# A change to a kernel

A Trainium2 kernel in raw Bass. Each change is traced through the code before it is run; then its result is given, and at the end why.

## The inputs

From the reference program:

~~~python
kernel_name = 'mk_conv_seq_d4_conv_nchw64_r4_4caf64'
~~~

The reference program's inputs, by name, type and shape:

~~~text
x: float32 [8, 16, 64, 64]
L0_conv_gn_w: float32 [16]
L0_conv_gn_b: float32 [16]
L0_conv_gate_w: float32 [16, 16]
L0_conv_gate_b: float32 [16]
L0_conv_upd_w: float32 [16, 16]
L0_conv_upd_b: float32 [16]
L1_conv_w1: float32 [96, 16]
L1_conv_g1: float32 [96]
L1_conv_b1: float32 [96]
L1_conv_m1: float32 [96]
L1_conv_v1: float32 [96]
L1_conv_wd: float32 [96, 1, 3, 3]
L1_conv_g2: float32 [96]
L1_conv_b2: float32 [96]
L1_conv_m2: float32 [96]
L1_conv_v2: float32 [96]
L1_conv_we: float32 [8, 16, 96]
L1_conv_g3: float32 [16]
L1_conv_b3: float32 [16]
L1_conv_m3: float32 [16]
L1_conv_v3: float32 [16]
L1_conv_wr: float32 [8, 16]
L1_conv_br: float32 [8]
L2_conv_w1: float32 [16, 16, 3, 3]
L2_conv_b1: float32 [16]
L2_conv_ow1: float32 [18, 16, 3, 3]
L2_conv_ob1: float32 [18]
L2_conv_g1: float32 [16]
L2_conv_be1: float32 [16]
L2_conv_w2: float32 [16, 16, 3, 3]
L2_conv_b2: float32 [16]
L2_conv_ow2: float32 [18, 16, 3, 3]
L2_conv_ob2: float32 [18]
L2_conv_g2: float32 [16]
L2_conv_be2: float32 [16]
L3_conv_centers1: float32 [16, 144]
L3_conv_gamma1: float32 [16]
L3_conv_beta1: float32 [16]
L3_conv_centers2: float32 [16, 144]
L3_conv_gamma2: float32 [16]
L3_conv_beta2: float32 [16]
~~~

## The kernel

This version passes the check below. Parts that the changes do not touch are left out, as marked.

~~~python
from contextlib import ExitStack
import numpy as np
import concourse.bass as bass
from concourse import mybir
F32 = mybir.dt.float32
I32 = mybir.dt.int32
BF16 = mybir.dt.bfloat16
ALU = mybir.AluOpType
ACT = mybir.ActivationFunctionType
AX = mybir.AxisListType
P = 128
B, C, H, W = 8, 16, 64, 64
N = H * W
CH = 512
NCH = N // CH
PIECE = N // 4
CR = CH // W
HID, NT = 96, B * 96 // P
Q = 32
NG3 = HID // Q
NGRP = B * NG3
E = 8
K = 9
PW = W + 2
# ... lines 25 to 33 left out
WB = [11, 11, 10]
NU = len(WB)
# ... lines 36 to 41 left out
TW = 22
# ... lines 43 to 49 left out
CHUNKS = [(8 * c + 1 if c else 0, min(8 * c + 9, H)) for c in range(NCHUNK)]
# ... lines 51 to 54 left out
REACH = 67
SPAN = REACH + 1
NG = 5
VEC = {}
for name, width in [("gn_w", 1), ("gn_b", 1), ("gate_b", 1), ("upd_b", 1), ("g3", 1), ("b3", 1), ("m3", 1),
# ... lines 60 to 79 stand in the diff
                    ("blkhot", BLK), ("steps", 2 * SPAN + 1), ("rows", BR), ("columns", W), ("ident_q", Q), ("ramp", W),
                    ("minus_q", 1), ("image4", 4), ("limit", 1), ("minus_limit", 1), ("mid", 1)]:
    CONST[name] = (sum(w for _, w in CONST.values()), width)
NCONST = sum(w for _, w in CONST.values())
def constants():
    c = np.zeros((P, NCONST), np.float32)
    p = np.arange(P)
    def put(name, value):
        o, w = CONST[name]
        c[:, o:o + w] = value
    put("ident", p[:, None] == p[None, :])
    put("same_image", p[:, None] // C == p[None, :] // C)
    put("same_channel", p[:, None] % C == p[None, :] % C)
    put("same_pair", p[:, None] // 2 == p[None, :] // 2)
    put("blkhot", p[:, None] % BLK == np.arange(BLK)[None, :])
# ... lines 95 to 112 left out
def build(nc, x, const, entries, vectors, weights, offset_weights, hidden_weights, out):
    with ExitStack() as ctx:
        SIZE = 53200
        arena = ctx.enter_context(nc.sbuf_tensor("arena", [P, SIZE], F32))
        taken = [0]
        def place(width, at=None):
            if at is None:
                at = taken[0]
                taken[0] += width
            assert at + width <= SIZE, (at, width)
            return at
        def ap(at, dims, p0=0, pn=P):
            return bass.AP(arena, at + p0 * SIZE, [[SIZE, pn]] + [list(d) for d in dims])
        def cols(at, n, p0=0, pn=P):
            return ap(at, [[1, n]], p0, pn)
        CON = place(NCONST)
        VE = place(NVEC)
        WR = place(NWREP)
        def con(name, i=0, n=None):
            o, w = CONST[name]
            return cols(CON + o + i, w if n is None else n)
# ... lines 134 to 151 stand in the diff
        assert 2 * K * Q <= (2 + NT) * P and K * 64 <= NGRP * Q and 2 * K * Q + K * 64 <= NT * K * Q
        BIG = taken[0]
        T_HID = [place(N) for _ in range(NT)]
        T_PAD = [place(PADN) for _ in range(4)]
        XIN = place(N)
        INS = ER * W
        GS = ER * TW
        RING = 3
# ... lines 160 to 162 left out
        assert (NB - 1) % 3 == 0
        G = IN_AT[2] + INK
        YA = G + RING * 3 * GS
        XA = YA + N
# ... lines 167 to 188 left out
        def ps(bank, off, n, pn=P):
            return psum[0:pn, bank, off:off + n]
# ... lines 191 to 194 left out
        def ap_ps(bank, dims, off=0):
            return bass.AP(psum, bank * CH + off, [[8 * CH, P]] + [list(d) for d in dims])
        def sem(name):
            return ctx.enter_context(nc.semaphore(name))
# ... lines 199 to 201 left out
        s_v, s_a = sem("vector_chain"), sem("scalar_chain")
        s_stat, s_grp, s_var, s_std, s_coef = (sem("stats_ready"), sem("group_sums_ready"), sem("variance_ready"),
                                               sem("deviation_ready"), sem("coefficients_ready"))
        s_w0, s_hw, s_wo = sem("gate_weights_ready"), sem("hidden_weights_loaded"), sem("out_weights_ready")
        s_xr0, s_xr1 = [sem("pair_0_spread_0"), sem("pair_0_spread_1")], [sem("pair_1_spread_0"), sem("pair_1_spread_1")]
        s_xr2, s_xr3 = sem("pair_2_spread"), sem("pair_3_spread")
        s_dvd = sem("depthwise_halves_by_vector")
        s_woz = sem("out_weights_cleared")
        s_lz, s_gb, s_lb = sem("scan_resets_written"), sem("layer0_biases_ready"), sem("layer0_bias_products_ready")
        s_gate, s_upd = sem("gate_products_ready"), sem("update_products_ready")
# ... lines 212 to 218 stand in the diff
        s_c1 = sem("hidden_products_ready")
        s_relu = sem("hidden_chunks_written")
        s_clip = sem("hidden_halves_clipped")
        s_dw, s_dwa = sem("depthwise_products_ready"), sem("depthwise_relu_written")
        s_diag = sem("diagonals_ready")
# ... lines 224 to 228 left out
        s_ob = sem("offset_bias_ready")
# ... lines 230 to 256 left out
        HALF = N // 2
        HALF_ROWS = H // 2 + 2
        def dw_bank(step):
            return 0 if (len(TENSOR_HALVES) - 1 - step) % 2 == 0 else 4
        def blocks_before(step):
            return 2 + sum(len(blocks) for blocks in BLOCKS[:step])
# ... lines 263 to 273 stand in the diff
        NBV = 2 * NT + 1 + NG3
        BV = small(NBV)
        BT2 = small(NT)
        S3, B3 = small(1), small(1)
        WDS = small(NT * K)
        XS = small(1)
        FM = small(4 * 4 * 8)
        FMAX = small(8)
        OB = small(2)
        OBQ = small(4)
        COUNT = small(1)
        ENTRY = small(6)
        LAST = small(1)
        C2 = small(2)
        T0, T1, T2, T3, T4, T5 = T_HID
# ... lines 289 to 350 left out
        def _(sp):
# ... lines 352 to 355 left out
            sp.dma_start(cols(CON, NCONST), const).then_inc(s_const, 16)
            sp.dma_start(cols(VE, NVEC), vectors).then_inc(s_vec, 16)
            sp.dma_start(cols(WR, NWREP), weights).then_inc(s_wrep, 16)
            sp.dma_start(cols(W_HID, NT * P), hidden_weights).then_inc(s_hw, 16)
            sp.wait_ge(s_padz, 1)
            for first in (0, W + HALO):
                for r in range(2):
                    sp.dma_start(bass.AP(xt_d.tensor, (r * XQ + first) * 4 * H * C, [[H * C, 4 * HALO], [1, H * C]]),
                                 cols(T_PAD[3], H * C, 0, 4 * HALO)).then_inc(s_zp, 16)
            for pair in (0, 2):
                for ch in range(NCH):
                    sp.wait_ge(s_xsum, ch + 1)
                    sp.dma_start(cols(spread_pair(pair, ch // 4), CH, Q * (ch % 4), Q),
                                 cols(XIN + ch * CH, CH, Q * pair, Q)
                                 ).then_inc(s_xr0[ch // 4] if pair == 0 else s_xr2, 16)
# ... lines 371 to 378 left out
            def arrange_batch(L, n):
                sp.wait_ge(s_ds[min(SLOTS * n + SLOTS, H - 1) // BLK], 64 * (L + 1))
# ... lines 381 to 384 left out
                def taps(ky, at, step, row, rows):
                    for axis in range(2):
                        sp.dma_start(bass.AP(batch_d.tensor, (2 * n * ER + axis * in_rows(n)) * W + at,
                                             [[2 * NB * INS, B], [step, 3], [1, rows * W]]),
                                     bass.AP(off_d.tensor, (axis * B * KP + 3 * (ky + 1)) * N + row * W,
                                             [[KP * N, B], [N, 3], [1, rows * W]])).then_inc(s_ar[n % 4], 16)
# ... lines 391 to 403 left out
            sp.wait_ge(s_c1, NCH * NT)
# ... lines 405 to 436 left out
        def _(dve):
            v = nc.vector
            count = [0]
            def link(ins):
                count[0] += 1
                ins.then_inc(s_v, 1)
                dve.wait_ge(s_v, count[0])
# ... lines 444 to 464 left out
            for ch in range(NCH):
                if ch % 2 == 0:
                    dve.wait_ge(s_x[ch // 2], 16)
                ins = chunk_stats(XIN, ch)
            link(ins)
            channel_stats()
            dve.wait_ge(s_vec, 16)
            v.tensor_scalar(cols(BV, NT), vec("v1", 0, NT), EPS, None, ALU.add)
            v.tensor_scalar(cols(BV + NT, NT), vec("v2", 0, NT), EPS, None, ALU.add)
# ... lines 474 to 479 stand in the diff
                return v.tensor_tensor(ap(at, [[width, B], [1, width]]),
                                       ap(WR + WREP[name][0], [[0, B], [1, width]]),
                                       ap(CON + o, [[C, B], [0, width]]), ALU.mult)
            by_image(W_GATE, "gate", C).then_inc(s_w0, 1)
            by_image(W_UPD, "upd", C).then_inc(s_w0, 1)
            norm_coefficients(0, 2, vec("gn_w"), vec("gn_b"))
            dve.wait_ge(s_coef, 1)
            dve.wait_ge(s_w0, 2)
            v.tensor_scalar(cols(W_GATE_X, P), cols(W_GATE, P), cols(NC_, 1), None, ALU.mult).then_inc(s_w0, 1)
            v.tensor_scalar(cols(W_UPD_X, P), cols(W_UPD, P), cols(NC_, 1), None, ALU.mult).then_inc(s_w0, 1)
            dve.wait_ge(s_lb, 1)
            v.tensor_tensor(cols(UB, 1), ps(7, 1, 1), vec("upd_b"), ALU.add)
            link(v.tensor_tensor(cols(GB, 1), ps(7, 0, 1), vec("gate_b"), ALU.add))
# ... lines 493 to 498 left out
            link(v.tensor_tensor(cols(B2Q + NG3, NG3), cols(SD2, NG3), vec("g2q", 0, NG3), ALU.mult))
# ... lines 500 to 504 left out
            link(v.tensor_tensor(cols(B2Q, NG3), vec("b2q", 0, NG3), cols(B2Q, NG3), ALU.subtract))
# ... lines 506 to 508 left out
            v.tensor_tensor(ap(WDS, [[K, NT], [1, K]]), ap(VE + VEC["wd"][0], [[K, NT], [1, K]]),
                            ap(BN + 2 * NT, [[1, NT], [0, K]]), ALU.mult).then_inc(s_bnc, 1)
            dve.wait_ge(s_gb, 1)
            dve.wait_ge(s_lz, 1)
            for ch in range(NCH):
                at = ch * CH
                dve.wait_ge(s_g_act, ch + 1)
                dve.wait_ge(s_upd, ch + 1)
                v.scalar_tensor_tensor(cols(T0 + at, CH), ps(4 + ch % 4, 0, CH), cols(UB, 1), cols(T3 + at, CH),
                                       ALU.add, ALU.mult).then_inc(s_blend, 1)
                dve.wait_ge(s_blend, ch + 1)
                link(v.tensor_tensor_scan(cols(T4 + at, CH), cols(T1 + at, CH), cols(T0 + at, CH), 0.0, ALU.mult,
                                          ALU.add))
                ins = v.tensor_tensor(ap(T5 + ch * CR, [[1, CR], [H, W]]), ap(T3 + at, [[W, CR], [1, W]]),
                                      ap(T4 + at, [[W, CR], [1, W]]), ALU.mult)
            link(ins)
# ... lines 525 to 545 stand in the diff
                part = cols(T_PAD[t % 4] + first * PW, (end - first) * PW)
                v.tensor_scalar(part, part, 6.0, None, ALU.min).then_inc(s_clip, 1)
            def clip_depthwise(step):
                t, half = TENSOR_HALVES[step]
                dve.wait_ge(s_dwa, 4 * step + 4)
                part = cols(T_HID[t] + half * HALF, HALF)
                v.tensor_scalar(part, part, 6.0, None, ALU.min).then_inc(s_hid, 1)
            def depthwise(t, half, first, end):
                if first == 0:
                    dve.wait_ge(s_clip, 2 * t + 2)
                acc = ap(T_HID[t] + half * HALF, [[W, H // 2], [1, W]])
                for k in range(first, end):
                    tap = ap(T_PAD[t % 4] + (half * H // 2 + k // 3) * PW + k % 3, [[PW, H // 2], [1, W]])
                    weight = cols(WDS + t * K + k, 1)
                    if k == 0:
                        link(v.tensor_scalar(acc, tap, weight, cols(BT2 + t, 1), ALU.mult, ALU.add))
                    else:
                        link(v.scalar_tensor_tensor(acc, tap, weight, acc, ALU.mult, ALU.add))
                if end == K:
# ... lines 565 to 634 stand in the diff
            v.memset(ap(XA + 3 * XW - 2, [[XW, H], [1, 4]]), 0.0)
            link(v.memset(cols(XA + (H + 2) * XW + 2, XN - (H + 2) * XW - 2), 0.0))
            for ch in range(NCH):
                dve.wait_ge(s_projn, ch + 1)
                v.tensor_tensor(xa_rows(ch), ap(PROJ + (ch % 2) * CH, [[W, CR], [1, W]]),
                                ap(XIN + ch * CH, [[W, CR], [1, W]]), ALU.add).then_inc(s_xa, 1)
            def copy_columns(L, g_):
                dve.wait_ge(s_tp, 8 * L + g_ + 1)
                v.tensor_copy(ap(XT + 4 * g_ * C, [[C, 4], [H // 2 * C, B], [1, C]]),
                              ap_ps(g_, [[P, 4], [C, B], [1, C]])).then_inc(s_xtv, 1)
            def bound_offsets(L, m):
# ... lines 646 to 651 left out
                v.tensor_tensor(ap(d1, [[W, 4 * 8], [1, W]], 0, 64), ap(d1, [[W, 4 * 8], [1, W]], 0, 64),
                                ap(CON + CONST["ramp"][0], [[0, 4 * 8], [1, W]], 0, 64), ALU.add).then_inc(s_d1, 1)
            def reach(L, m):
# ... lines 655 to 657 left out
                if m == 3:
                    dve.wait_ge(s_red, 4 * (L + 1))
                    v.tensor_reduce(cols(FMAX, 8), ap(FM, [[1, 8], [8, 16]]), AX.X, ALU.max).then_inc(s_am, 1)
            def batch(L, n):
# ... lines 662 to 665 left out
                for u in range(NU):
                    unit = NU * n + u
                    part = lambda at: ap(at + u * TW, [[W, rows], [1, 2 * WB[u]]])
                    term = lambda d: ap(g_at(unit, d), [[TW, rows], [1, 2 * WB[u]]])
                    dve.wait_ge(s_nd, UNITS * L + unit + 1)
                    v.scalar_tensor_tensor(term(0), term(0), 0.0, part(tx), ALU.min, ALU.mult)
                    v.scalar_tensor_tensor(term(1), term(1), 1.0, part(tx), ALU.subtract, ALU.mult)
                    v.scalar_tensor_tensor(term(2), part(ty), 0.0, part(tx), ALU.min, ALU.mult).then_inc(s_g, 1)
                    if u == 1 and 1 <= n < NB - 1:
                        spread_windows(L, n + 1)
            def spread_windows(L, n):
                c, parts = window_rows(n)
                dve.wait_ge(s_zc[c % 2], 64 * (NCHUNK // 2 * L + c // 2 + 1))
                dve.wait_ge(s_un, UNITS * L + NU * max(n - 1, 0))
                for a, b in parts:
                    for i in range(2):
                        ins = spread_part(v, c, a, b, i)
                ins.then_inc(s_zv, 1)
# ... lines 684 to 700 left out
            def far_block(L):
# ... lines 702 to 727 left out
                v.tensor_tensor(ap(FW, [[C, B], [1, C]]),
                                ap(WR + WREP[f"cw{L}"][0] + kx * C + ky * (3 * C), [[0, B], [1, C]]),
                                ap(CON + CONST["same_image"][0], [[C, B], [0, C]]), ALU.mult).then_inc(s_rw, 1)
# ... lines 731 to 887 left out
        def _(act):
# ... lines 889 to 896 left out
            a.activation(cols(ROUT, 1), con("mid"), ACT.Sigmoid)
            act.wait_ge(s_gb, 1)
            for ch in range(NCH):
                act.wait_ge(s_gate, ch + 1)
                a.activation(cols(T3 + ch * CH, CH), ps(ch % 4, 0, CH), ACT.Sigmoid, bias=cols(GBN, 1), scale=-1.0)
                a.activation(ap(T1 + ch * CH + 1, [[W, CR], [1, W - 1]]), ap_ps(ch % 4, [[W, CR], [1, W - 1]], 1),
                             ACT.Sigmoid, bias=cols(GB, 1)).then_inc(s_g_act, 1)
            act.wait_ge(s_g_act, NCH)
            for ch in range(NCH):
                first = max(ch * CR, 1)
                many = ch * CR + CR - first
                ins = a.activation(ap(T2 + first, [[1, many], [H, W]]), ap(T3 + first * W, [[W, many], [1, W]]),
# ... lines 909 to 914 stand in the diff
                    act.wait_ge(s_zp, 64)
                if t >= 4:
                    act.wait_ge(s_dw, 4 + 4 * max(step for step, part in enumerate(TENSOR_HALVES) if part[0] == t - 4))
                    act.wait_ge(s_dvd, sum(part[0] <= t - 4 for part in VECTOR_HALVES))
                for i in range(4):
                    ch = 4 * half + i
                    act.wait_ge(s_c1, NCH * t + ch + 1)
                    a.activation(pad_rows(T_PAD[t % 4], ch * CR + 1, 1), ap_ps(bank + i, [[W, CR], [1, W]]),
                                 ACT.Relu, bias=cols(BN + NT + t, 1), scale=cols(BN + t, 1)).then_inc(s_relu, 1)
            def depthwise_relu(step):
# ... lines 925 to 940 stand in the diff
            for ch in range(NCH):
                act.wait_ge(s_proj, ch + 1)
                if ch >= 2:
                    act.wait_ge(s_xa, ch - 1)
                a.activation(cols(PROJ + (ch % 2) * CH, CH), ps((ch + 4) % 8, 0, CH), ACT.Identity, bias=cols(B3, 1),
                             scale=cols(S3, 1)).then_inc(s_projn, 1)
            def copy_columns(L, g_):
                act.wait_ge(s_tp, 8 * L + g_ + 1)
                a.activation(ap(XT + 4 * g_ * C, [[C, 4], [H // 2 * C, B], [1, C]]),
                             ap_ps(g_, [[P, 4], [C, B], [1, C]]), ACT.Copy).then_inc(s_xta, 1)
            def copy_offsets(L, m):
# ... lines 952 to 954 left out
                for i in range(4):
                    act.wait_ge(s_cv, 16 * L + 4 * m + i + 1)
                    a.activation(cols(RAW + m % 2 * NATS + i * CH, CH), ps(conv_bank(m) + i, 0, CH), ACT.Identity,
                                 bias=cols(OB + L, 1)).then_inc(s_cve, 1)
            def spread_windows(L, n):
                c, parts = window_rows(n)
                act.wait_ge(s_zc[c % 2], 64 * (NCHUNK // 2 * L + c // 2 + 1))
                act.wait_ge(s_un, UNITS * L + NU * max(n - 1, 0))
                for a, b in parts:
                    for i in (2, 3):
                        ins = nc.scalar.activation(*spread_views(c, a, b, i), ACT.Copy, scale=con("image4", i, 1))
                ins.then_inc(s_za, 1)
            def distances(L, n):
                act.wait_ge(s_in[n % 3], in_count(L, n))
                tx = cols(in_at(n, 0), in_rows(n) * W)
                a.activation(tx, tx, ACT.Abs, bias=con("minus_q")).then_inc(s_u, 1)
            def y_terms(L, unit):
                n, u = divmod(unit, NU)
                if unit >= RING:
                    act.wait_ge(s_un, UNITS * L + unit - RING + 1)
                part = ap(in_at(n, 1) + u * TW, [[W, in_rows(n)], [1, 2 * WB[u]]])
                term = lambda d: ap(g_at(unit, d), [[TW, in_rows(n)], [1, 2 * WB[u]]])
                a.activation(term(0), part, ACT.Copy, scale=-1.0)
                a.activation(term(1), part, ACT.Abs).then_inc(s_nd, 1)
            def copy_samples(L, unit):
                n, u = divmod(unit, NU)
                w, bank = WB[u], unit % 2 * 2
                act.wait_ge(s_un, UNITS * L + unit + 1)
# ... lines 983 to 992 left out
            def copy_rows(L, j):
# ... lines 994 to 996 left out
                for s in range(2):
                    for own, new in row_parts(4 + 2 * (j % 2) + s, s, rho, y, min(GR * j + GR + 1, H) - y):
                        ins = a.activation(own, new, ACT.Copy)
                ins.then_inc(s_yc, 1)
            act.wait_ge(s_ob, 1)
            for L in range(2):
                act.wait_ge(s_xa, NCH * (L + 1))
                copy_offsets(L, 0)
                for g_ in (0, 2, 4, 6):
                    copy_columns(L, g_)
# ... lines 1007 to 1017 stand in the diff
                act.wait_ge(s_xs[1], 64 * (L + 1))
                for unit in range(UNITS):
                    if unit == 2 * NU:
                        for m in range(4):
                            act.wait_ge(s_ds[m], 64 * (L + 1))
                        act.wait_ge(s_red, 4 * (L + 1))
                    copy_samples(L, unit)
                    n, u = divmod(unit, NU)
                    if unit + RING < UNITS:
                        y_terms(L, unit + RING)
                    if u == NU - 1 and n + 2 < NB:
                        distances(L, n + 2)
                        spread_windows(L, n + 2)
# ... lines 1031 to 1035 left out
                for ch in range(NCH):
                    a.activation(cols(YA + ch * CH, CH), cols(YA + ch * CH, CH), ACT.Relu, bias=cols(NC_ + 1, 1),
                                 scale=cols(NC_, 1)).then_inc(s_nrm, 1)
            for L in range(2):
# ... lines 1040 to 1059 left out
                if L == 0:
                    act.wait_ge(s_cz, 1)
                    for i in range(4):
                        a.activation(ap(XP3 + i * PAIRN + PW + 1, [[PW, REGION], [1, W]]),
                                     ap(D3 + 2 * i * CH, [[W, REGION], [1, W]]), ACT.Relu, bias=cols(NC_ + 1, 1),
                                     scale=cols(NC_, 1)).then_inc(s_x3, 1)
                else:
                    for ch in range(NCH):
                        act.wait_ge(s_fin, ch + 1)
                        a.activation(cols(OUT3 + ch * CH, CH), cols(D3 + ch * CH, CH), ACT.Relu,
                                     bias=cols(NC_ + 1, 1)).then_inc(s_res, 1)
        @block.tensor
        def _(pe):
            t_ = nc.tensor
            def group_sums(n, mask):
                pe.wait_ge(s_stat, n + 1)
                t_.matmul(ps(0, 0, 2), con(mask), cols(MV, 2), start=True, stop=True).then_inc(s_grp, 1)
# ... lines 1077 to 1081 left out
            t_.matmul(ps(7, 1, 1), cols(W_UPD, P), cols(NC_ + 1, 1), start=True, stop=True).then_inc(s_lb, 1)
            pe.wait_ge(s_w0, 4)
            for ch in range(NCH):
# ... lines 1085 to 1092 left out
                t_.matmul(ps(4 + ch % 4, 0, CH), cols(W_UPD_X, P), cols(XIN + ch * CH, CH), start=True,
                          stop=True).then_inc(s_upd, 1)
# ... lines 1095 to 1097 left out
            def first_hidden():
                for ch in range(NCH):
                    pe.wait_ge(s_xsum, ch + 1)
                    t_.matmul(ps(dw_bank(ch // 4) + ch % 4, 0, CH), cols(W_HID, P), cols(XIN + ch * CH, CH), start=True,
                              stop=True).then_inc(s_c1, 1)
            def hidden(t, half, bank):
# ... lines 1104 to 1110 left out
                for i in range(4):
                    for j in range(4):
                        pair = (4 * t + j) // (2 * NG3)
                        ins = t_.matmul(ps_q(j, bank + i), cols(W_HID + t * P + Q * j, Q, Q * i, Q),
                                        cols(spread_pair(pair, half), CH, Q * i, Q), start=True, stop=True)
# ... lines 1116 to 1122 stand in the diff
                    pe.wait_ge(s_dwa, 4 * (step - 1))
                if step >= 1:
                    pe.wait_ge(s_relu, 4 * blocks_before(step))
                pe.wait_ge(s_clip, 2 * t + half + 1)
                pending = list(BLOCKS[step])
                for k in range(K):
                    if k == FIRST_TAP:
                        if step >= 1:
# ... lines 1131 to 1139 stand in the diff
                            row = (4 * half + j) * CR + k // 3
                            ins = t_.matmul(ps_q(j, dw_bank(step) + i), cols(W_DIAG + (t * K + k) * Q, Q, Q * i, Q),
                                            ap(T_PAD[t % 4] + row * PW + k % 3, [[PW, CR], [1, W]], Q * i, Q),
                                            start=(k == 0), stop=(k == K - 1))
                            if k == K - 1 and j == 3:
                                ins.then_inc(s_dw, 1)
            def project(half):
                mine = [[n for n in range(2 * NG3 * pair, 2 * NG3 * (pair + 1)) if (n // 4, half) not in VECTOR_HALVES]
                        for pair in range(4)]
                wide = [(part, t, pair) for part, (t, pair, half_) in enumerate(WIDE) if half_ == half]
                for m in range(2 * NG3):
                    for j in range(4):
                        for pair in range(4):
                            n = 2 * NG3 * pair + m
                            if n not in mine[pair]:
                                continue
# ... lines 1156 to 1165 stand in the diff
                            ins = t_.matmul(ps_q(pair, 4 * (1 - half) + j), cols(W_WIDE + part * Q, Q),
                                            cols(T_HID[t] + half * HALF + j * CH, CH), start=False, stop=True)
                        ins.then_inc(s_proj, 1)
            first_hidden()
            pe.wait_ge(s_diag, NT)
            for step in range(len(TENSOR_HALVES)):
                depthwise(step)
            pe.wait_ge(s_wo, 1)
            for half in range(2):
                pe.wait_ge(s_hid, 1 + max(step for step, part in enumerate(TENSOR_HALVES) if part[1] == half))
# ... lines 1176 to 1178 left out
            for L in range(2):
# ... lines 1180 to 1198 left out
                def sample(unit):
                    n, u = divmod(unit, NU)
                    w, bank = WB[u], unit % 2 * 2
                    pe.wait_ge(s_g, UNITS * L + unit + 1)
# ... lines 1203 to 1205 left out
                    if unit >= 2:
                        pe.wait_ge(s_se, UNITS * L + unit - 1)
# ... lines 1208 to 1225 left out
                def contract(j, first=0, end=K):
# ... lines 1227 to 1232 left out
                    for k in range(first, end):
                        for r in range(2):
                            for s in range(2):
                                bank = 4 + 2 * (j % 2) + s
# ... lines 1237 to 1271 left out
                def far_block():
# ... lines 1273 to 1275 left out
                    for ax in range(2):
                        axis = 1 - ax
# ... lines 1278 to 1286 left out
                    t_.matmul(ps(1, 0, BPX), cols(FW, P), cols(FACC, BPX), start=True, stop=True).then_inc(s_rp, 1)
# ... lines 1288 to 1328 left out
            for L in range(2):
# ... lines 1330 to 1338 left out
                group_sums(3 + L, "same_channel")
        @block.gpsimd
        def _(pool):
            g = nc.gpsimd
            g.memset(ap(T1, [[W, H]]), 0.0)
            g.memset(ap(T2, [[H, W]]), 0.0).then_inc(s_lz, 1)
            for buf in T_PAD:
                whole = H * C // PW + 1 if buf == T_PAD[3] else 1
                g.memset(cols(buf, whole * PW + 1), 0.0)
                g.memset(ap(buf + (whole + 1) * PW - 1, [[PW, H - whole], [1, 2]]), 0.0)
                ins = g.memset(cols(buf + (PW - 1) * PW - 1, PW + 1), 0.0)
# ... lines 1350 to 1355 stand in the diff
                pool.wait_ge(s_xta, 4 * L + groups[0])
                pool.wait_ge(s_xtv, 4 * L + groups[1])
                for half in range(2):
                    for r in range(2):
                        g.dma_start(bass.AP(xt_d.tensor, ((r * XQ + HALO) * 4 * H + half * H // 2 + first) * C,
                                             [[4 * H * C, W], [H * C, 4], [1, (end - first) * C]]),
                                     ap(XT + r * 4 * H // 2 * C + first * C, [[H // 2 * C, 4], [1, (end - first) * C]],
                                        64 * half, 64)).then_inc(s_xs[part], 16)
            def load_windows(L, c):
# ... lines 1365 to 1370 left out
                for r in range(2):
                    for blk, many in ((0, NBK - 1), (NBK - 1, 1)):
                        g.dma_start(ap(ZC + c % 2 * ZCS + blk * ZCB, [[ZCB, many], [1, (end - first) * C]], 64 * r, 64),
                                     bass.AP(xt_d.tensor, ((r * XQ + X0[blk]) * 4 * H + first) * C,
                                             [[H * C, 4 * QW], [X0[1] * 4 * H * C, many], [1, (end - first) * C]])
# ... lines 1376 to 1384 left out
                                            [[0, QW // 2], [2 * NB * INS, 4], [1, 2 * in_rows(n) * W]])
                                    ).then_inc(s_in[n % 3], 16)
            for pair in (1, 3):
                for ch in range(NCH):
                    pool.wait_ge(s_xsum, ch + 1)
# ... lines 1390 to 1395 stand in the diff
                store_columns(L, 1)
                load_windows(L, 0)
                load_batch(L, 0)
                load_windows(L, 1)
                load_batch(L, 1)
# ... lines 1401 to 1408 left out
def layout(i):
    f = lambda a: np.ascontiguousarray(np.asarray(a), dtype=np.float32)
# ... lines 1411 to 1413 left out
    def vec(name, value):
        o, w = VEC[name]
        vectors[:, o:o + w] = value.reshape(P, w)
    def wrep(name, value):
        o, w = WREP[name]
        weights[:, o:o + w] = value.reshape(P, w)
    per_channel = lambda a: np.tile(f(a), B)
    for name, key in [("gn_w", "L0_conv_gn_w"), ("gn_b", "L0_conv_gn_b"), ("gate_b", "L0_conv_gate_b"),
# ... lines 1422 to 1425 left out
                      ("beta1", "L3_conv_beta2")]:
        vec(name, per_channel(i[key]))
    by_tile = lambda a: np.tile(f(a), (B,) + (1,) * (f(a).ndim - 1)).reshape(NT, P, -1).transpose(1, 0, 2)
    for name in ("g1", "b1", "m1", "v1", "g2", "b2", "m2", "v2"):
        vec(name, by_tile(i["L1_conv_" + name]))
# ... lines 1431 to 1437 stand in the diff
        ob[1, :, :, :K] = f(i[f"L2_conv_ob{n + 1}"]).reshape(K, 2)[:, 0]
        vec(f"ob{n}", ob)
# ... lines 1440 to 1448 stand in the diff
        w = f(i[f"L2_conv_w{n + 1}"]).reshape(C, C, K)
        samp = offset_weights[n, :, 2 * K * Q:].reshape(2, 4, C, K, 4, C)
        for axis in range(2):
            for b in range(2):
                conv[:, b, :, axis, :, b, :K] = ow[:, 1 - axis].transpose(1, 2, 0)
        for b in range(4):
            samp[:, b, :, :, b, :] = w.transpose(1, 2, 0)
        wrep(f"cw{n}", per_image(w.transpose(1, 2, 0).reshape(C, -1)))
        cen = f(i[f"L3_conv_centers{n + 1}"])
        wrep(f"dt{n}", per_image(cen.reshape(C, C, K).transpose(1, 2, 0).reshape(C, -1)))
        wrep(f"cn{n}", per_image(cen))
    w1 = f(i["L1_conv_w1"])
    hidden_weights = np.zeros((P, NT, 4, Q), np.float32)
    for t in range(NT):
# ... lines 1463 to 1480 left out
~~~

## The check

Each version is built for the chip and then run in the instruction-level simulator with its race detector on. The run must end, and the outputs must be finite and agree with the reference within bounds. A version can fail by a data race, a semaphore race, a deadlock, NaN or inf, wrong values, a read of memory that it has not written, or a refusal by the build. The simulator fills memory that was never written with NaN and refuses most reads of bytes that still belong to an earlier tile.

## Change 1, to the kernel above

~~~diff
--- before.py
+++ after.py
@@ -60,20 +60,20 @@
                     ("v3", 1), ("dg0", 1), ("dbe0", 1), ("db0", 1), ("dg1", 1), ("dbe1", 1), ("db1", 1),
                     ("gamma0", 1), ("beta0", 1), ("gamma1", 1), ("beta1", 1),
                     ("g1", NT), ("b1", NT), ("m1", NT), ("v1", NT), ("g2", NT), ("b2", NT), ("m2", NT),
-                    ("v2", NT), ("wd", NT * K), ("br", E), ("ob0", 1), ("ob1", 1), ("g2q", NG3), ("b2q", NG3),
+                    ("v2", NT), ("wd", NT * K), ("br", 1), ("ob0", 1), ("ob1", 1), ("g2q", NG3), ("b2q", NG3),
                     ("m2q", NG3), ("v2q", NG3)]:
     VEC[name] = (sum(w for _, w in VEC.values()), width)
 NVEC = sum(w for _, w in VEC.values())
 WREP = {}
-for name, width in [("gate", C), ("upd", C), ("wr", E),
+for name, width in [("gate", C), ("upd", C), ("wr", P),
                     ("cw0", K * C), ("cw1", K * C), ("dt0", K * C),
                     ("dt1", K * C), ("cn0", K * C), ("cn1", K * C), ("we", NG3 * E * C)]:
     WREP[name] = (sum(w for _, w in WREP.values()), width)
 NWREP = sum(w for _, w in WREP.values())
-TENSOR_HALVES = ((0, 0), (0, 1), (1, 0), (2, 0), (2, 1), (3, 0), (4, 0), (5, 0), (4, 1))
-VECTOR_HALVES = ((1, 1), (3, 1), (5, 1))
-BLOCKS = (((1, 0), (1, 1)), ((2, 0), (2, 1)), ((3, 0),), ((3, 1),), ((4, 0),), ((4, 1), (5, 0)), ((5, 1),), (), ())
-ROUTE_STEP = 2
+TENSOR_HALVES = ((0, 0), (1, 0), (1, 1), (2, 0), (3, 0), (4, 0), (4, 1), (5, 0), (5, 1))
+VECTOR_HALVES = ((0, 1), (2, 1), (3, 1))
+BLOCKS = (((1, 0), (1, 1)), ((2, 0), (2, 1)), ((3, 0), (3, 1)), ((4, 0), (4, 1)), ((5, 0), (5, 1)), (), (), (), ())
+ROUTE_STEP, MIX_STEP = 7, 8
 FIRST_TAP, SECOND_TAP = 3, 6
 CONST = {}
 for name, width in [("ident", P), ("same_image", P), ("same_channel", P), ("same_pair", P),
@@ -134,18 +134,18 @@
         def vec(name, i=0, n=1, pn=P):
             o, _ = VEC[name]
             return cols(VE + o + i, n, 0, pn)
-        SMALL = place(800)
+        SMALL = place(720)
         small_at = [SMALL]
         def small(n):
             small_at[0] += n
-            assert small_at[0] <= SMALL + 800
+            assert small_at[0] <= SMALL + 720
             return small_at[0] - n
         MATS = place(2 * P + NT * P + NGRP * Q + NT * K * Q)
         W_GATE, W_UPD, W_HID = MATS, MATS + P, MATS + 2 * P
         W_OUT = W_HID + NT * P
         W_WIDE = place(4 * Q)
         W_DIAG = W_OUT + NGRP * Q
-        W_XS, W_WR = W_GATE, W_UPD
+        W_XS, W_MIX = W_GATE, W_UPD
         W_GATE_X, W_UPD_X = W_DIAG, W_DIAG + P
         W_CONV = [MATS, W_DIAG]
         W_S64 = [W_OUT, W_DIAG + 2 * K * Q]
@@ -212,7 +212,8 @@
         s_g_act, s_blend = sem("gate_chunks_ready"), sem("update_chunks_ready")
         s_xsum, s_pool_w, s_route, s_rsig = (sem("layer0_ready"), sem("pooled_weights_ready"),
                                              sem("routing_logits_ready"), sem("routing_ready"))
-        s_rl = sem("routing_biased")
+        s_mixw, s_mix, s_wide = (sem("routing_spread_over_channels"), sem("mixed_weights_ready"),
+                                 sem("wide_weights_ready"))
         s_bn, s_bnstd = sem("bn_variance_ready"), sem("bn_deviation_ready")
         s_bnc = sem("bn_coefficients_ready")
         s_padz = sem("hidden_padding_cleared")
@@ -263,11 +264,12 @@
         XR = T_HID[4]
         WIDE = [(t, pair, half) for t, half in VECTOR_HALVES for pair in range(4)
                 if any(n // (2 * NG3) == pair for n in range(4 * t, 4 * t + 4))]
-        assert len(WIDE) == 4
+        assert len(WIDE) <= 4
         def spread_pair(pair, half):
             return XR + (2 * pair + half) * CH
         STAT, MV, GV, NC_ = small(6 * NCH), small(4), small(4), small(4)
-        ROUT, ROUTL = small(B * E), small(B * E)
+        ROUT = small(max(B, C))
+        XSP = small(NCH)
         BN = small(3 * NT)
         B2Q = small(2 * NG3)
         GB, GBN, UB = small(1), small(1), small(1)
@@ -474,6 +476,14 @@
             v.tensor_scalar(cols(BV + 2 * NT + 1, NG3), vec("v2q", 0, NG3), EPS, None, ALU.add)
             v.tensor_scalar(cols(BV + 2 * NT, 1), vec("v3"), EPS, None, ALU.add).then_inc(s_bn, 1)
             dve.wait_ge(s_const, 16)
+            for L in range(2):
+                ins = v.tensor_tensor(cols(OB + L, 1), vec(f"ob{L}"), con("mid"), ALU.add)
+            v.memset(cols(OBQ, 4), 0.0)
+            link(ins)
+            for axis in range(2):
+                ins = v.tensor_scalar(cols(OBQ + 2 * axis, 2, 64 * axis, 64), cols(OB, 2, 64 * axis, 64), 0.25, None,
+                                      ALU.mult)
+            ins.then_inc(s_ob, 1)
             dve.wait_ge(s_wrep, 16)
             def by_image(at, name, width):
                 o, _ = CONST["same_image"]
@@ -525,21 +535,9 @@
             dve.wait_ge(s_a, 1)
             link(v.tensor_tensor_scan(cols(T1, N), cols(T2, N), cols(T5, N), 0.0, ALU.mult, ALU.add))
             for ch in range(NCH):
-                v.tensor_tensor(ap(XIN + ch * CH, [[W, CR], [1, W]]), ap(XIN + ch * CH, [[W, CR], [1, W]]),
-                                ap(T1 + ch * CR, [[1, CR], [H, W]]), ALU.add).then_inc(s_xsum, 1)
-            dve.wait_ge(s_bnc, 1)
-            for L in range(2):
-                ins = v.tensor_tensor(cols(OB + L, 1), vec(f"ob{L}"), con("mid"), ALU.add)
-            link(ins)
-            link(v.memset(cols(OBQ, 4), 0.0))
-            for axis in range(2):
-                ins = v.tensor_scalar(cols(OBQ + 2 * axis, 2, 64 * axis, 64), cols(OB, 2, 64 * axis, 64), 0.25, None,
-                                      ALU.mult)
-            ins.then_inc(s_ob, 1)
-            for t in range(NT):
-                v.tensor_tensor(ap(W_DIAG + t * K * Q, [[Q, K], [1, Q]]),
-                                ap(CON + CONST["ident_q"][0], [[0, K], [1, Q]]),
-                                ap(WDS + t * K, [[1, K], [0, Q]]), ALU.mult).then_inc(s_diag, 1)
+                v.tensor_tensor_reduce(ap(XIN + ch * CH, [[W, CR], [1, W]]), ap(XIN + ch * CH, [[W, CR], [1, W]]),
+                                       ap(T1 + ch * CR, [[1, CR], [H, W]]), 1.0, 0.0, ALU.add, ALU.add,
+                                       cols(XSP + ch, 1)).then_inc(s_xsum, 1)
             def clip_hidden(t, half):
                 first, end = (0, HALF_ROWS) if half == 0 else (HALF_ROWS, PW)
                 dve.wait_ge(s_relu, NCH * t + (5 if half == 0 else NCH))
@@ -565,70 +563,48 @@
                     v.tensor_scalar(acc, acc, 0.0, 6.0, ALU.max, ALU.min).then_inc(s_dvd, 1)
             def pool_channels():
                 dve.wait_ge(s_xsum, NCH)
-                link(v.tensor_reduce(cols(XS, 1), cols(XIN, N), AX.X, ALU.add))
-                v.tensor_tensor(ap(W_WR, [[E, B], [1, E]]), ap(WR + WREP["wr"][0], [[0, B], [1, E]]),
-                                ap(CON + CONST["same_image"][0], [[C, B], [0, E]]), ALU.mult)
-                v.tensor_copy(cols(W_XS, P), ap(XS, [[0, P]])).then_inc(s_pool_w, 1)
-            def bias_route():
-                dve.wait_ge(s_route, 1)
-                v.scalar_tensor_tensor(ap(ROUTL, [[E, B], [1, E]]),
-                                       ap_ps(dw_bank(ROUTE_STEP + 1), [[E, B], [1, E]]), 1.0 / N,
-                                       ap(VE + VEC["br"][0], [[0, B], [1, E]]), ALU.mult, ALU.add).then_inc(s_rl, 1)
-            def mix_experts():
+                link(v.tensor_reduce(cols(XS, 1), cols(XSP, NCH), AX.X, ALU.add))
+                v.tensor_scalar(cols(W_XS, B), ap(CON + CONST["same_image"][0], [[C, B]]), cols(XS, 1), None,
+                                ALU.mult).then_inc(s_pool_w, 1)
+            def spread_routing():
                 dve.wait_ge(s_rsig, 1)
-                mixed = T_HID[5]
-                for g_ in range(NG3):
-                    ins = v.tensor_tensor(ap(mixed + g_ * B * E * C, [[E * C, B], [C, E], [1, C]]),
-                                          ap(WR + WREP["we"][0] + g_ * E * C, [[0, B], [C, E], [1, C]]),
-                                          ap(ROUT, [[E, B], [1, E], [0, C]]), ALU.mult)
-                link(ins)
-                dve.wait_ge(s_woz, 1)
-                for g_ in range(NG3):
-                    for odd in range(2):
-                        ins = v.tensor_reduce(ap(W_OUT + (NG3 * odd + g_) * Q + odd * C, [[2 * NG3 * Q, B // 2], [1, C]]),
-                                              ap(mixed + (g_ * B + odd) * E * C, [[2 * E * C, B // 2], [1, C], [C, E]]),
-                                              AX.X, ALU.add)
-                link(ins)
-                for part, n in [(part, n) for part, (t, pair, _) in enumerate(WIDE) for n in range(4 * t, 4 * t + 4)
-                                if n // (2 * NG3) == pair]:
-                    ins = v.tensor_copy(cols(W_WIDE + part * Q, Q, Q * (n % 4), Q), cols(W_OUT + n * Q, Q, Q * (n % 4), Q))
-                ins.then_inc(s_wo, 1)
+                v.tensor_tensor(ap(W_MIX, [[C, B], [1, C]]), ap(CON + CONST["same_channel"][0], [[0, B], [1, C]]),
+                                ap(ROUT, [[1, B], [0, C]]), ALU.mult).then_inc(s_mixw, 1)
             clip_hidden(0, 0)
             clip_hidden(0, 1)
             pool_channels()
+            depthwise(0, 1, 0, 3)
             clip_hidden(1, 0)
+            depthwise(0, 1, 3, 4)
             clip_hidden(1, 1)
-            depthwise(1, 1, 0, 2)
             clip_depthwise(0)
-            depthwise(1, 1, 2, 4)
+            depthwise(0, 1, 4, 8)
             clip_hidden(2, 0)
-            depthwise(1, 1, 4, 6)
+            depthwise(0, 1, 8, K)
+            clip_depthwise(1)
             clip_hidden(2, 1)
-            bias_route()
-            depthwise(1, 1, 6, 8)
-            clip_depthwise(1)
-            depthwise(1, 1, 8, K)
+            depthwise(2, 1, 0, 3)
+            clip_depthwise(2)
             clip_hidden(3, 0)
-            mix_experts()
-            clip_depthwise(2)
+            depthwise(2, 1, 3, 5)
             clip_hidden(3, 1)
+            depthwise(2, 1, 5, 6)
+            clip_depthwise(3)
+            clip_hidden(4, 0)
+            depthwise(2, 1, 6, 8)
+            clip_hidden(4, 1)
+            depthwise(2, 1, 8, K)
+            clip_depthwise(4)
+            clip_hidden(5, 0)
             depthwise(3, 1, 0, 2)
-            clip_depthwise(3)
+            clip_hidden(5, 1)
             depthwise(3, 1, 2, 4)
-            clip_hidden(4, 0)
-            depthwise(3, 1, 4, 6)
-            clip_depthwise(4)
-            depthwise(3, 1, 6, 8)
-            clip_hidden(4, 1)
-            depthwise(3, 1, 8, K)
-            clip_hidden(5, 0)
             clip_depthwise(5)
-            clip_hidden(5, 1)
-            depthwise(5, 1, 0, 3)
+            depthwise(3, 1, 4, 7)
             clip_depthwise(6)
-            depthwise(5, 1, 3, 7)
+            depthwise(3, 1, 7, K)
             clip_depthwise(7)
-            depthwise(5, 1, 7, K)
+            spread_routing()
             clip_depthwise(8)
             dve.wait_ge(s_dw, 4 * len(TENSOR_HALVES))
             v.memset(cols(XA, 2 * XW + 2), 0.0)
@@ -909,6 +885,12 @@
                                    ACT.Identity, bias=1.0, scale=-1.0)
             ins.then_inc(s_a, 1)
             act.wait_ge(s_bnc, 1)
+            act.wait_ge(s_upd, NCH)
+            for t in range(NT):
+                for k in range(K):
+                    ins = a.activation(cols(W_DIAG + (t * K + k) * Q, Q), con("ident_q"), ACT.Copy,
+                                       scale=cols(WDS + t * K + k, 1))
+                ins.then_inc(s_diag, 1)
             act.wait_ge(s_padz, 1)
             def hidden(t, half, bank):
                 if t == 3:
@@ -925,16 +907,23 @@
                 t, half = TENSOR_HALVES[step]
                 for i in range(4):
                     act.wait_ge(s_dw, 4 * step + i + 1)
-                    if t == NT - 1:
-                        act.wait_ge(s_wo, 1)
                     a.activation(cols(T_HID[t] + half * HALF + i * CH, CH), ps(dw_bank(step) + i, 0, CH), ACT.Relu,
                                  bias=cols(B2Q + (4 * t + i) % NG3, 1)).then_inc(s_dwa, 1)
             hidden(0, 0, dw_bank(0))
             hidden(0, 1, dw_bank(1))
             for step in range(len(TENSOR_HALVES)):
                 if step == ROUTE_STEP:
-                    act.wait_ge(s_rl, 1)
-                    a.activation(cols(ROUT, B * E), cols(ROUTL, B * E), ACT.Sigmoid).then_inc(s_rsig, 1)
+                    act.wait_ge(s_route, 1)
+                    a.activation(cols(ROUT, B), ps(dw_bank(step + 1), 0, B), ACT.Sigmoid, bias=vec("br"),
+                                 scale=1.0 / N).then_inc(s_rsig, 1)
+                if step == MIX_STEP:
+                    act.wait_ge(s_mix, 1)
+                    act.wait_ge(s_woz, 1)
+                    for odd in range(2):
+                        ins = a.activation(ap(W_OUT + odd * (NG3 * Q + C), [[2 * NG3 * Q, B // 2], [Q, NG3], [1, C]]),
+                                           ap_ps(dw_bank(step + 1), [[2 * C, B // 2], [P, NG3], [1, C]], odd * C),
+                                           ACT.Copy)
+                    ins.then_inc(s_wo, 1)
                 for t, half in BLOCKS[step]:
                     hidden(t, half, dw_bank(step + 1))
                 depthwise_relu(step)
@@ -1007,11 +996,10 @@
                 copy_offsets(L, 1)
                 copy_offsets(L, 2)
                 distances(L, 0)
-                for unit in range(RING - 1):
+                for unit in range(RING):
                     y_terms(L, unit)
+                spread_windows(L, 0)
                 copy_offsets(L, 3)
-                y_terms(L, RING - 1)
-                spread_windows(L, 0)
                 distances(L, 1)
                 spread_windows(L, 1)
                 act.wait_ge(s_xs[0], 64 * (L + 1))
@@ -1116,7 +1104,14 @@
                     ins.then_inc(s_c1, 1)
             def route(bank):
                 pe.wait_ge(s_pool_w, 1)
-                t_.matmul(ps(bank, 0, B * E), cols(W_XS, P), cols(W_WR, B * E), start=True, stop=True).then_inc(s_route, 1)
+                t_.matmul(ps(bank, 0, B), cols(WR + WREP["wr"][0], P), cols(W_XS, B), start=True,
+                          stop=True).then_inc(s_route, 1)
+            def mix_experts(bank):
+                pe.wait_ge(s_mixw, 1)
+                for g_ in range(NG3):
+                    ins = t_.matmul(ps(bank, g_ * P, P), cols(WR + WREP["we"][0] + g_ * P, P), cols(W_MIX, P),
+                                    start=True, stop=True)
+                ins.then_inc(s_mix, 1)
             def depthwise(step):
                 t, half = TENSOR_HALVES[step]
                 if step >= 2:
@@ -1131,9 +1126,10 @@
                             pe.wait_ge(s_dwa, 4 * step)
                         if step == ROUTE_STEP:
                             route(dw_bank(step + 1))
-                    if k == SECOND_TAP and step == ROUTE_STEP:
-                        pe.wait_ge(s_rl, 1)
-                    if pending and k == (SECOND_TAP if step == ROUTE_STEP or len(pending) < len(BLOCKS[step]) else FIRST_TAP):
+                    if k == SECOND_TAP and step == MIX_STEP:
+                        pe.wait_ge(s_rsig, 1)
+                        mix_experts(dw_bank(step + 1))
+                    if pending and k == (SECOND_TAP if len(pending) < len(BLOCKS[step]) else FIRST_TAP):
                         hidden(*pending.pop(0), dw_bank(step + 1))
                     for i in range(4):
                         for j in range(4):
@@ -1156,10 +1152,11 @@
                             t, i = divmod(n, 4)
                             ins = t_.matmul(ps_q(pair, 4 * (1 - half) + j), cols(W_OUT + n * Q, Q, Q * j, Q),
                                             cols(T_HID[t] + half * HALF + i * CH, CH, Q * j, Q), start=(n == mine[pair][0]),
-                                            stop=(not wide and m == 2 * NG3 - 1))
+                                            stop=(m == 2 * NG3 - 1 and pair not in [pair_ for _, _, pair_ in wide]))
                         if m == 2 * NG3 - 1 and not wide:
                             ins.then_inc(s_proj, 1)
                 if wide:
+                    pe.wait_ge(s_wide, 1)
                     pe.wait_ge(s_dvd, len(VECTOR_HALVES))
                     for j in range(4):
                         for part, t, pair in wide:
@@ -1350,6 +1347,13 @@
             ins.then_inc(s_padz, 1)
             g.memset(cols(W_WIDE, 4 * Q), 0.0)
             g.memset(cols(W_OUT, NGRP * Q), 0.0).then_inc(s_woz, 1)
+            def fill_wide_weights():
+                pool.wait_ge(s_wo, 1)
+                pool.wait_ge(s_woz, 1)
+                for part, n in [(part, n) for part, (t, pair, _) in enumerate(WIDE) for n in range(4 * t, 4 * t + 4)
+                                if n // (2 * NG3) == pair]:
+                    ins = g.tensor_copy(cols(W_WIDE + part * Q, Q, Q * (n % 4), Q), cols(W_OUT + n * Q, Q, Q * (n % 4), Q))
+                ins.then_inc(s_wide, 1)
             def store_columns(L, part):
                 first, end = ((0, 20), (20, 32))[part]
                 groups = (3, 2) if part == 0 else (4, 4)
@@ -1390,6 +1394,7 @@
                     g.dma_start(cols(spread_pair(pair, ch // 4), CH, Q * (ch % 4), Q),
                                 cols(XIN + ch * CH, CH, Q * pair, Q)
                                 ).then_inc(s_xr1[ch // 4] if pair == 1 else s_xr3, 16)
+            fill_wide_weights()
             pool.wait_ge(s_zp, 64)
             for L in range(2):
                 store_columns(L, 0)
@@ -1431,7 +1436,7 @@
     vec("wd", by_tile(f(i["L1_conv_wd"]).reshape(HID, K)))
     for name in ("g2", "b2", "m2", "v2"):
         vec(name + "q", np.tile(f(i["L1_conv_" + name]).reshape(NG3, Q).T, (P // Q, 1)))
-    vec("br", np.tile(f(i["L1_conv_br"]), (P, 1)))
+    vec("br", np.repeat(f(i["L1_conv_br"]), C))
     for n in (0, 1):
         ob = np.zeros((2, 2, 2, KP), np.float32)
         ob[0, :, :, :K] = f(i[f"L2_conv_ob{n + 1}"]).reshape(K, 2)[:, 1]
@@ -1440,9 +1445,8 @@
     per_image = lambda a: np.tile(f(a), (B, 1))
     wrep("gate", per_image(f(i["L0_conv_gate_w"]).T))
     wrep("upd", per_image(f(i["L0_conv_upd_w"]).T))
-    wrep("wr", per_image(f(i["L1_conv_wr"]).T))
-    wrep("we", np.tile(f(i["L1_conv_we"]).transpose(2, 0, 1).reshape(NG3, Q, E * C).transpose(1, 0, 2).reshape(Q, -1),
-                       (P // Q, 1)))
+    wrep("wr", np.repeat(per_image(f(i["L1_conv_wr"]).T), C, axis=1))
+    wrep("we", np.tile(f(i["L1_conv_we"]).reshape(E * C, NG3, 1, Q), (1, 1, P // Q, 1)))
     for n in (0, 1):
         ow = f(i[f"L2_conv_ow{n + 1}"]).reshape(K, 2, C, K)
         conv = offset_weights[n, :, :2 * K * Q].reshape(P // Q, 2, C, 2, K, 2, KP)
~~~

### Trace

1. Hunks in order.
- `VEC["br"]` width 1, `WREP["wr"]` width P; new `TENSOR_HALVES`, `VECTOR_HALVES`, `BLOCKS`; `ROUTE_STEP, MIX_STEP = 7, 8`.
- `SMALL` 720; `W_MIX` aliases `W_UPD`; semaphores `s_mixw`, `s_mix`, `s_wide`; `ROUT` 16 wide, `XSP` 8 wide.
- VectorE: OB/OBQ block moved early; `tensor_tensor_reduce` into `XSP`; `W_DIAG` build removed; new `pool_channels`, `spread_routing`; new schedule.
- ScalarE: builds `W_DIAG`; routing sigmoid from PSUM; copies the mix into `W_OUT`; L2 order changed.
- TensorE: new `route`, `mix_experts`; `stop` flag; wait on `s_wide`.
- GpSimd: `fill_wide_weights`. Host: new layouts of `br`, `wr`, `we`.

2. Space. `small` shrinks by 128−16−8 = 104 words and the limit by 80, so it fits. `wr` grows by 120 words, `br` shrinks by 7, `SMALL` by 80: net +33 words. The total against `SIZE` cannot be formed; lines 160 to 162 and 167 to 188 are left out.

3. OB block. The memset of `OBQ` carries no semaphore, and `link(ins)` puts the increment on the earlier OB add. Is the memset ordered before the `tensor_scalar` into `OBQ`? They overlap: axis 0 writes columns 0–1 on partitions 0–63. This is a write after a write in one VectorE queue, which the Trainium skill, PSUM — Partial Sum Buffer, states is strict FIFO. The old `link(v.memset(...))` is gone, so only queue order holds the pair. It stays a possible race. The OB read is closed by the link; inputs by `s_vec` and `s_const`.

4. `XSP`. Each chunk's instruction increments `s_xsum`, and `pool_channels` waits `s_xsum >= NCH` before its reduce. `XS` is linked. `W_XS` aliases `W_GATE`, whose last TensorE readers precede layer 0's result. The removed VectorE `wait_ge(s_bnc, 1)` guarded `WDS` reads. `depthwise(0,1,0,3)` waits `s_clip >= 2`, downstream of ScalarE's `act.wait_ge(s_bnc, 1)`, so the order survives.

5. `W_DIAG` on ScalarE. It aliases `W_GATE_X` and `W_UPD_X`. `act.wait_ge(s_upd, NCH)` covers the update matmuls, and the `s_gate` waits cover the gate ones. `s_diag` reaches 6, matching `pe.wait_ge(s_diag, NT)`.

6. Banks. With 9 steps, `dw_bank` is 0 on even steps and 4 on odd ones. `blocks_before` for steps 0..8 gives 2, 4, 6, 8, 10, 12, 12, 12, 12. Hidden blocks in step s use `dw_bank(s+1)`. The first comes at k=3 behind `s_dwa >= 4*step`. The second comes at k=6; the waits at the head of `hidden` are left out.

7. Pad reuse. Hidden t=4 (step 3) overwrites `T_PAD[0]`: `s_dw >= 4 + 4*0` and `s_dvd >= 1`, the latter from `depthwise(0, 1, 8, K)`. Hidden t=5 (step 4) overwrites `T_PAD[1]`: t=1 sits at steps 1 and 2, so `s_dw >= 12` and `s_dvd >= 1`. Both are reachable earlier. `XR = T_HID[4]` is read until hidden (5,1) in step 4. The first write to `T_HID[4]` is `depthwise_relu(5)`, behind `s_dw >= 21`, later in matmul order.

8. Deadlock among clips. TensorE step s waits `s_clip >= 2t+half+1`: 1, 3, 4, 5, 7, 9, 10, 11, 12. The `clip_depthwise` calls ahead of each clip:
- clip 5 follows `clip_depthwise(0)`, needed at step 3;
- clip 7 follows (2), needed at step 4;
- clip 9 follows (3), needed at step 5;
- clip 11 follows (4), needed at step 7.
Every one refers to an earlier step. `clip_hidden(t,0)` needs `s_relu >= 8t+5`, both blocks of step t−1. Clip 3 needs 13 from step 0, and `clip_depthwise(0)` comes after clip 4. No cycle here.

9. Route at step 7, k=3, bank `dw_bank(8)` = 0. It follows `s_dwa >= 28`, so step 6's bank 0–3 reads are complete. ScalarE reads it after `s_route` and increments `s_rsig`.

10. Who writes bank 0 next? Step 8 depthwise has `dw_bank(8)` = 0 and starts at k=0 with `ps_q(j, 0 + i)`. Its waits: `s_dwa >= 4*(8-1)` = 28, `s_relu >= 48`, `s_clip >= 12`. None comes after the sigmoid: ScalarE's order is `depthwise_relu(6)` (reaching 28), sigmoid at the head of step 7, `depthwise_relu(7)` (reaching 32). `pe.wait_ge(s_dwa, 4 * step)` = 32 arrives only at k=3 of step 8, and `pe.wait_ge(s_rsig, 1)` only at k=6.

11. In the old code, `pe.wait_ge(s_rl, 1)` at k=6 of the route step held the next write to that bank; the change removes it. Could `s_clip >= 12` close the gap? `clip_hidden(5, 1)` waits only `s_relu >= 48` and precedes `spread_routing`, so it knows nothing of `s_rsig`. The write `ps_q(j, 0)` at k=0 covers the 512 columns of bank 0 on quadrant j, including the columns 0–7 that the sigmoid reads over all partitions. No semaphore orders TensorE's write after ScalarE's read. The Trainium skill, PSUM — Partial Sum Buffer, says to guard PSUM by bank and quadrant. In time the sigmoid probably ends during taps 3–8 of step 7, so values would likely be right, but the order is missing on every schedule.

12. Mix at step 8, k=6, bank `dw_bank(9)`: (9−1−9) % 2 = 1, so bank 4. It follows `s_dwa >= 32`. `s_mixw` comes from `spread_routing` after `clip_depthwise(7)`, which needs only `s_dwa >= 32`, so no cycle. Output is 384 columns, inside one bank. `W_MIX` aliases `W_UPD`, long dead.

13. Values. Route: out[e·16+c', b] = Σ wr[e,c]·XS[b,c], with bias `br[e]` per partition. `W_MIX`[(e,c), (b,c')] = [c=c']·r[e,b]. The mix gives out[(rep,q), (b,c')] per group g. The copy reads column g·128 + (2·pair+odd)·16 and writes block 6·pair + 3·odd + g at column odd·16, the old layout. `project(0)` writes bank 4 behind `pe.wait_ge(s_wo, 1)`.

14. WIDE: (0,1) gives pair 0, (2,1) pair 1, (3,1) pair 2; three parts. Half 1 `mine`: pair 0 = 4,5; pair 1 = 6,7; pair 2 = 16,17; pair 3 all six. Each group has its `start`, and pair 3 now gets its `stop`. `fill_wide_weights` waits `s_wo` and `s_woz`; TensorE waits `s_wide`.

15. L2 reorder: `y_terms(L, 2)` and `spread_windows(L, 0)` move ahead of `copy_offsets(L, 3)`. Whether `g_at(2, d)` overlaps buffers still in use depends on lines left out.

16. Weighing. The unordered pair of steps 10–11, the sigmoid's read of bank 0 against step 8's first depthwise matmuls, is shown by printed lines and holds on every schedule. The `OBQ` pair of step 3 is earlier but only possible, and is of the same kind. The forecast is a data race on PSUM bank 0.

Verdict before the run: it fails with a data race (chance of passing: 12 in 100).

### Result

The version failed with a data race.

~~~text
RaceCondition: Single-core race (core 0)
WRITE(arena) without proper synchronization with prior op WRITE(arena) which is DVE instruction #17, but this WRITE is only synchronized with DVE instructions through #16.
Prior Instruction I-465 : DVE Memset out=[dt.float32@arena_set+2708:[[53200, 128], [1, 4]]] mode=Const constant=0 
Current Instruction I-467 : DVE TensorScalarPtr wait:S[vector_chain]>=3 out=[dt.float32@arena_set+2708:[[53200, 64], [1, 2]]] in=[dt.float32@arena_set+2706:[[53200, 64], [1, 2]], 0.25] op0=AluOpType.mult reverse0=False op1=AluOpType.bypass reverse1=False apply_transpose=False is_tensor_scalar_addr=False is_scalar_tensor_tensor=False is_tensor_tensor_scan=False negate_second_output=False 
~~~

## Trying a fix

Step 3 found it: I-465, the `OBQ` memset, is DVE #17, while I-467's wait reaches only #16, the second `OB` add. Linking the memset supplies both orders. Steps 10 and 11 name a second missing order, mended by waiting for `s_rsig` before step 8 writes bank 0.

~~~diff
--- before.py
+++ after.py
@@ -479,6 +479,5 @@
             for L in range(2):
                 ins = v.tensor_tensor(cols(OB + L, 1), vec(f"ob{L}"), con("mid"), ALU.add)
-            v.memset(cols(OBQ, 4), 0.0)
-            link(ins)
+            link(v.memset(cols(OBQ, 4), 0.0))
             for axis in range(2):
                 ins = v.tensor_scalar(cols(OBQ + 2 * axis, 2, 64 * axis, 64), cols(OB, 2, 64 * axis, 64), 0.25, None,
@@ -1117,4 +1116,6 @@
                 if step >= 2:
                     pe.wait_ge(s_dwa, 4 * (step - 1))
+                if step == MIX_STEP:
+                    pe.wait_ge(s_rsig, 1)
                 if step >= 1:
                     pe.wait_ge(s_relu, 4 * blocks_before(step))
@@ -1128,5 +1129,4 @@
                             route(dw_bank(step + 1))
                     if k == SECOND_TAP and step == MIX_STEP:
-                        pe.wait_ge(s_rsig, 1)
                         mix_experts(dw_bank(step + 1))
                     if pending and k == (SECOND_TAP if len(pending) < len(BLOCKS[step]) else FIRST_TAP):
~~~

The linked memset is the last of the three writes, so its wait also covers both `OB` adds, and the chain count stays the same. The moved wait cannot deadlock: the sigmoid needs only `s_route`, which TensorE issues in step 7, and ScalarE's earlier work. No space is added. What remains is a fault hidden in the left-out lines, such as the ring of `y_terms` or the arena total, so passing is likely but not sure. Chance of passing: 77 in 100.

The patched version failed with a data race.

~~~text
RaceCondition: Single-core race (core 0)
READ(arena) without proper synchronization with prior op WRITE(arena) that updates convolution_weights_loaded to 16, but this READ only waited on convolution_weights_loaded >= 0. The prior op is SDMA packets on HWDGE queue of SP (qSPDynamicHW) engines 0,1,2,3,4,5,6,7,8,9,10,11,12,13,14,15 (#28 on engine 0).
Prior Instruction I-98 :  SP DMACopy wait:S[hidden_products_ready]>=48 out=[dt.float32@arena_set+3100:[[53200, 128], [1, 576]]] in=[dt.float32@in_offset_weights_set:[[1152, 128], [1, 576]]] queue=qSPDynamicHW mode=Copy oob_is_err=True cce_op=AluOpType.bypass single_packet=False ant_dge_precooked=True  update:S[convolution_weights_loaded]+=16
[cut]
~~~

### A second try, on top of the first

The `OBQ` fault is gone from the message; a third, which it hid, now shows. I-98 is SP's load of convolution weights over 576 columns from 3100. Since I-467 reads `OB` at 2706, 326 words into `SMALL`, `MATS` starts at 2380 + 720 = 3100. The load therefore covers `W_GATE` and `W_UPD`, which are `W_XS` and `W_MIX`. It waits only for `s_c1` at 48, counted in step 4, because `BLOCKS` is empty afterwards. `ROUTE_STEP, MIX_STEP = 7, 8` put the reads of both matrices after that count, whereas the old route ran in step 2. The message is cut before the reader; the `route` matmul's read of `W_XS` is likely. A repair can hold SP until `mix_experts` has completed: `s_mix` covers both reads and, through `s_mixw`, the write of `W_MIX`. Moving the matrices would cost space.

~~~diff
--- before.py
+++ after.py
@@ -405,4 +405,5 @@
                     taps(1, KR * W, W, H - 1, 1)
             sp.wait_ge(s_c1, NCH * NT)
+            sp.wait_ge(s_mix, 1)
             sp.dma_start(cols(W_CONV[0], 2 * K * Q), offset_weights[0, :, 0:2 * K * Q]).then_inc(s_wc, 16)
             sp.wait_ge(s_proj, NCH)
~~~

The increment of `s_mix` sits on the last of the three mix matmuls, after the route on the same TensorE queue, so the load follows every use of `W_XS` and `W_MIX`. The pair spreads that the hidden blocks need are issued earlier by SP, so no cycle is visible. The remaining risks are a load over `W_OUT` in left-out lines that misses the new GpSimd copy, and the reordered `y_terms` and `spread_windows`. A pass is likelier than not. Chance of passing: 75 in 100.

The patched version passed the check.

The run confirms that the patched version, which was not run on a chip, satisfies the check. The wait on `s_mix` cures the overwrite, but the load, which could start after the last hidden products of step 4, now starts only after the mix in step 8. SP's next printed wait, on `s_proj`, already came after the depthwise steps. "Moving the matrices would cost space" is false for `W_MIX`: by the printed aliases and loads, 128 words of `W_HID` past the 576 are free after step 4. `W_XS` needs 8 words elsewhere. No message reported the bank 0 pair, and the moved `s_rsig` wait was not tested alone.

## Why change 1 failed

The rule that decides the first fault comes from the message: an overlapping write in the arena must be synchronized with the earlier write, even when both are in the VectorE queue. The old code met it with `link(v.memset(cols(OBQ, 4), 0.0))`. Step 3 leaned on the strict FIFO order of the VectorE queue, which the message does not accept. The Trainium skill, VectorE: DVE Perf Modes, measures stale data for a read after a write. This pair is a write after a write, and its harm on a chip is unsettled.

The second fault has its own rule: a DMA that reuses words last used by another engine's compute must be issued behind a semaphore that follows that last use. The wait on `s_c1` was such a semaphore only while the route belonged to step 2, with hidden blocks still to come behind it, and the experts were mixed by VectorE without a matrix in the 576 words that the load fills. Nothing else printed kept the load behind the route.

The trace in hindsight. The forecast of a data race came true by another pair than the one that step 16 ranked first. Step 3 found the reported pair. Its "stays a possible race" and step 16's "only possible" are false: on every schedule the wait before the `tensor_scalar` reaches only the `OB` add ahead of the memset.

The check never reported the pair of steps 10 and 11. The waits in TensorE's `depthwise` are all printed, so step 10's "none" stands, and the pair was likely real; only the definition of `ps_q` is left out. The patched version closes it before step 8's first write.

Steps 4 and 12 cleared the aliases of `W_XS` and `W_MIX` by their earlier users alone and missed the next one: `W_CONV[0]` is `MATS`, over the same words. The second run showed that "long dead" did not make them free to use so late. The lines that fill `W_CONV` were not printed before the second try, but `W_CONV` and SP's wait on `s_c1` were.

Steps 2, 6 and 15 rested on left-out lines. The patched version leaves the space total and the order of step 15 unchanged, and it passed.

To carry over. When a moved VectorE block drops the `link` around a memset, check which instruction carries the increment: the check refuses a later overlapping write in the same queue unless a wait that reaches the memset or a later compute instruction of that queue, or an explicit drain, comes between. Rank such an early pair ahead of races later in the kernel. When a use of aliased words moves later, look for the next owner of those words as well as the last one, and check what its load waits for.
